# A change to a kernel

A Trainium2 kernel in raw Bass. Each change is traced through the code before it is run; then its result is given, and at the end why.

## The inputs

From the reference program:

~~~python
kernel_name = 'mk_adj_ffn_d1_adj_r2_2ec9cd'
~~~

The reference program's inputs, by name, type and shape:

~~~text
x: float32 [4096, 128]
adj: int32 [4096, 4096]
L0_gnn_inlayer2: float32 [4096, 128]
L0_gnn_W: float32 [128, 128]
L0_gnn_b: float32 [128]
L0_gnn_w1: float32 [128]
L0_gnn_b1: float32 [1]
L0_gnn_w2: float32 [128]
L0_gnn_b2: float32 [1]
L0_ffn_gate_w: float32 [128, 8]
L0_ffn_gate_b: float32 [8]
L0_ffn_W1: float32 [8, 128, 256]
L0_ffn_b1: float32 [8, 256]
L0_ffn_W2: float32 [8, 256, 128]
L0_ffn_b2: float32 [8, 128]
~~~

## The kernel

This version passes the check below. Parts that the changes do not touch are left out, as marked.

~~~python
from contextlib import ExitStack
import concourse.bass as bass
from concourse import mybir
P = 128
ALU = mybir.AluOpType
ACT = mybir.ActivationFunctionType
F32 = mybir.dt.float32
F16 = mybir.dt.float16
U8 = mybir.dt.uint8
U32 = mybir.dt.uint32
I32 = mybir.dt.int32
AX_X = mybir.AxisListType.X
RMAX = bass.bass_isa.ReduceOp.max
SLOPE = 0.01
STEEP = 1.0 - SLOPE
LN_EPS = 1e-5
X_SCALE = 1024.0
W_SCALE = 256.0
C_SCALE = 64.0
ROUND = 2.0 ** 23
C_LIFT = 10.0
Y_LIFT = 8.25
BELOW = 1.0 - 2.0 ** -11
def gnn_moe_kernel(nc, x, adj, in2, gnn_w, gnn_b, gnn_w1, gnn_b1, gnn_w2, gnn_b2,
                   gate_w, gate_b, W1, b1, W2, b2, sorted_x, choice_y, out):
    N, D = x.shape
    E, _, H = W1.shape
    NK = N // P
    ST = 512
    NS = N // ST
    TS = ST // P
    Q = 4
    QJ = N // Q
    NB = QJ // P
    PR = 128
    NP = ST // PR
    PS_ = PR // 32
    SLOTS = 8
    STEPS = 8
    CR = 5
    FC = H // P
    LAG = 2
    RW = D + 4
    TW = 256
    TP = TW // P
    XR = 12
    YR = 12
    HR = 3
    HRD = 3
    GR = 3
    HEAD = 6
    CH = 4
    GROUP = ((0, CH * TS), (CH * TS, HEAD * TS), (HEAD * TS, HEAD * TS + TS), (HEAD * TS + TS, NK))
    NT = (2 * HEAD * ST + E * (TW - 1)) // TW
    STEPS_D = [(s, e) for s in range(HEAD, NS) for e in range(E)]
    ND = len(STEPS_D)
    NT1 = CH * ST * 2 // TW + E - 1
    FIRST = 6
    AIDED = 5
    ITEMS = [("dense", j) for j in range(FIRST)] + [("tile", t) for t in range(NT)] + [("dense", j) for j in range(FIRST, ND)]
    assert D == P and NS % 2 == 0 and FC == 2 and SLOTS == 2 * NP and TP == 2
    assert sorted_x.shape == (NT * TW, RW) and choice_y.shape == (2 * N + YR * TP * P, D)
    with ExitStack() as ctx:
        def sb(name, shape, dt=F32):
            return ctx.enter_context(nc.sbuf_tensor(name, shape, dt))
        def sem(name):
            return ctx.enter_context(nc.semaphore(name))
        bank = ctx.enter_context(nc.psum_tensor("bank", [P, 8, 512], F32))
        maskT = sb("maskT", [P, 2, ST // 32, NB, 32, 4], U8)
        mask = sb("mask", [P, SLOTS, PS_, QJ], U8)
        g_row = sb("g_row", [P, N])
        Y = sb("Y", [P, NK, D])
        x2 = sb("x2", [P, NK, D])
        share1 = sb("share1", [P, N])
        rows = sb("rows", [P, NK, RW])
        share3 = sb("share3", [P, N])
        c = sb("c", [P, CR, ST])
        w1h = sb("w1h", [P, E, H], F16)
        w1l = sb("w1l", [P, E, H], F16)
        w2hl = sb("w2hl", [P, E * FC, 2, D], F16)
        r_word = sb("r_word", [P, NK])
        halves_of = lambda w: w.bitcast(F16).rearrange("p (n v) -> p n v", v=2)
        g_hi, g_lo = (halves_of(g_row[:])[:, :, v] for v in (1, 0))
        r_hi, r_lo = (halves_of(r_word[:])[:, :, v] for v in (1, 0))
        c_hi, c_lo = (c[:].bitcast(F16).rearrange("p r (n v) -> p r n v", v=2)[:, :, :, v] for v in (1, 0))
        y_hi, y_lo = (Y[:].bitcast(F16)[:, :, v * D:v * D + D] for v in range(2))
# ... lines 87 to 126 left out
        all_rows = sb("all_rows", [P, D])
        oT = sb("oT", [P, ST])
        empty = sb("empty", [P, ST], F16)
        steep_e = sb("steep_e", [P, 1])
        all_h = sb("all_h", [P, D + 1], F16)
# ... lines 132 to 139 left out
        xs = sb("xs", [P, TS, D])
        xT = sb("xT", [P, 2, ST], F16)
        g_raw = [w[:].rearrange("p t d -> p (t d)") for w in (xs, xn2)]
        gate_sb = sb("gate_sb", [P, E])
# ... lines 144 to 160 left out
        def carve(words):
            at[0] += words
            return hid[:, at[0] - words:at[0]]
# ... lines 164 to 166 left out
        xtT = carve(2 * TW).bitcast(F16).rearrange("p (r v t) -> p r v t", r=2, v=2)
        hd = carve(GR * FC * ST).rearrange("p (r f t) -> p r f t", r=GR, f=FC)
        hw = HR * FC * TW // 2
        h = g_row[:, 0:2 * FC * TW].rearrange("p (r f t) -> p r f t", r=2, f=FC)
        hh, hl = (g_row[:, 2 * FC * TW + v * hw:2 * FC * TW + (v + 1) * hw].bitcast(F16).rearrange(
            "p (r f t) -> p r f t", r=HR, f=FC) for v in range(2))
        y_sb = Y[:].rearrange("p k d -> p (k d)")[:, 0:YR * TP * D].rearrange("p (r s d) -> p r s d", r=YR, s=TP)
        at32 = maskT[:].rearrange("p a b c d e -> p (a b c d e)").bitcast(F32)
        hdw = HRD * FC * ST // 2
        hdh, hdl = (at32[:, v * hdw:(v + 1) * hdw].bitcast(F16).rearrange("p (r f t) -> p r f t", r=HRD, f=FC) for v in range(2))
        yin = [w.rearrange("p (v t d) -> p v t d", v=2, t=TS) for w in
               [at32[:, 2 * hdw + 2 * ST * i:2 * hdw + 2 * ST * i + 2 * ST] for i in range(5)]
               + [Y[:].rearrange("p k d -> p (k d)")[:, YR * TP * D:YR * TP * D + 2 * ST]]]
        gr = share1[:, :]
        lg = gr[:, 0:256].rearrange("p (n e) -> p n e", e=E)
# ... lines 182 to 208 left out
        fill = share3[:, 0:YR * TP * RW].rearrange("p (n w) -> p n w", w=RW)
        xTd = [share3[:, w:w + ST].bitcast(F16).rearrange("p (v t) -> p v t", v=2) for w in (YR * TP * RW, 0, ST)]
        xT_of = lambda s: xT[:] if s < HEAD else xTd[s - HEAD]
        b2_raw = gr[0:1, 3072:3072 + E * D]
        b2_low = share3[0:1, YR * TP * RW:YR * TP * RW + E * D // 2].bitcast(F16)
# ... lines 214 to 222 left out
        adj_in = [sem(f"adj_in{i}") for i in range(2)]
        adj_part = [sem(f"adj_part{i}") for i in range(8)]
        pool_const = sem("pool_const")
        pool_step = sem("pool_step")
        dve_const = sem("dve_const")
        brep_done = sem("brep_done")
        gc_done = sem("gc_done")
        S_step = sem("S_step")
        b2_in = sem("b2_in")
        b2_hi = sem("b2_hi")
        b2_lo = sem("b2_lo")
        b2_split = sem("b2_split")
        ranks_const = sem("ranks_const")
        fill_made = sem("fill_made")
        filled = sem("filled")
        g_copied = sem("g_copied")
        in2t_ready = sem("in2t_ready")
        in2t_act = sem("in2t_act")
        fcol_made = sem("fcol_made")
        pmax_ready = sem("pmax_ready")
        amax_ready = sem("amax_ready")
        bias_ready = sem("bias_ready")
        f1row_ready = sem("f1row_ready")
        grow_ready = sem("grow_ready")
        ru_exp = sem("ru_exp")
        mv1_ready = sem("mv1_ready")
        sd1_ready = sem("sd1_ready")
        nmrs_ready = sem("nmrs_ready")
        rs1_ready = sem("rs1_ready")
        S_ready = sem("S_ready")
        xin_made = sem("xin_made")
        all_ready = sem("all_ready")
        yf_made = sem("yf_made")
        yh_made = sem("yh_made")
        yl_first = sem("yl_first")
        yl_made = sem("yl_made")
        ghi_made = sem("ghi_made")
        glo_first = sem("glo_first")
        glo_made = sem("glo_made")
        w_step = sem("w_step")
        wsplit = sem("wsplit")
        gate_split = sem("gate_split")
        whi_made = sem("whi_made")
        b1_ready = sem("b1_ready")
        b1_copied = sem("b1_copied")
        dve_step = sem("dve_step")
        turned = sem("turned")
        c_ready = sem("c_ready")
        c_used = sem("c_used")
        oT_copied = sem("oT_copied")
        n_ready = sem("n_ready")
        post_step = sem("post_step")
        empty_ready = sem("empty_ready")
        mv2_ready = sem("mv2_ready")
        sd2_ready = sem("sd2_ready")
        rinv_ready = sem("rinv_ready")
        att_ready = sem("att_ready")
        xs_ready = sem("xs_ready")
        xn2_ready = sem("xn2_ready")
        xt_ready = sem("xt_ready")
        x2_kept = sem("x2_kept")
        nmr_ready = sem("nmr_ready")
        lgp_ready = sem("lgp_ready")
        lg_kept = sem("lg_kept")
        xld_ready = sem("xld_ready")
        xtok_ready = sem("xtok_ready")
        xtc_ready = sem("xtc_ready")
        lgd_ready = sem("lgd_ready")
        pr_ready = sem("pr_ready")
        sel_ready = sem("sel_ready")
        rank_ready = sem("rank_ready")
        slot_ready = sem("slot_ready")
        cw_ready = sem("cw_ready")
        expert_ready = sem("expert_ready")
        ids_moved = sem("ids_moved")
        sorted_in = [sem(f"sorted_in{v}") for v in range(2)]
        xt_in = [sem(f"xt_in{i}") for i in range(XR)]
        turned_x = sem("turned_x")
        xtT_ready = sem("xtT_ready")
        h_ready = sem("h_ready")
        gelu_done = sem("gelu_done")
        hh_done = sem("hh_done")
        hl_done = sem("hl_done")
        ffn2_done = sem("ffn2_done")
        y_done = sem("y_done")
        y_out = [sem(f"y_out{i}") for i in range(YR)]
        dh_ready = sem("dh_ready")
        dgelu_done = sem("dgelu_done")
        dhigh_done = sem("dhigh_done")
        dlow_done = sem("dlow_done")
        d2_done = sem("d2_done")
        dadded = sem("dadded")
        yin_in = [sem(f"yin_in{i}") for i in range(HEAD)]
        first_added = sem("first_added")
        out_added = sem("out_added")
        late_added = sem("late_added")
        late_out = sem("late_out")
        out_done = sem("out_done")
        def need(eng, s, v):
            if not (isinstance(v, int) and v <= 0):
                eng.wait_ge(s, v)
        def by_chunk(t):
            return t.rearrange("(q b a e) d -> q a b e d", q=Q, b=NB, a=32, e=4)
        dst_k = lambda t, q: t[32 * q:32 * q + 32].rearrange("a (b e) d -> a b (e d)", e=4)
        by_k = lambda t: t.rearrange("(p k) d -> p k d", p=P)
        adj_v = adj.rearrange("(t s i) (q j) -> t q i s j", s=ST // 32, i=32, q=Q)
        out_v = out.rearrange("(n t p) d -> n p t d", t=TS, p=P)
        sums = bank[:, 5:8:2, :].rearrange("p b (t c) -> p b t c", c=256)
        ROWS = (1, 2, 5, 6, 7, 4)
        AHEAD = 8
        TURN = (0, 1, 2, 5)
        HB = (2, 4)
        TX = 3
        EARLY = 2
        YB = (6, 1)
        HD = ((2, 3), (4, 0))
        CHOOSE = 12
        block = ctx.enter_context(nc.Block())
        @block.sync
        def _(sp):
            half = NK // 2
            sp.dma_start(W_sb[:], gnn_w).then_inc(small_in, 16)
            for v, src in enumerate((gnn_w1, gnn_w2)):
                sp.dma_start(w_col[:, v:v + 1], src.rearrange("(p a) -> p a", a=1)).then_inc(small_in, 16)
            for n in range(2):
                part = slice(n * half, (n + 1) * half)
                sp.dma_start(in2_j[:, part], by_k(in2)[:, part]).then_inc(in2_in[n], 16)
            sp.wait_ge(f1row_ready, NB)
            sp.dma_start(x2[:], x.rearrange("(n p) d -> p n d", p=P)).then_inc(xn_in, 16)
            sp.wait_ge(c_used, NK)
            sp.wait_ge(yh_made, NK // 4)
            sp.wait_ge(S_ready, 1)
            sp.wait_ge(adj_in[0], 64)
            sp.dma_start(w1raw, W1.rearrange("e d f -> d e f")).then_inc(w_in, 16)
            sp.dma_start(w2raw, W2.rearrange("e (c f) d -> f (e c) d", c=FC)).then_inc(w_in, 16)
            sp.dma_start(b2_raw, b2.rearrange("(a e) d -> a (e d)", a=1)).then_inc(b2_in, 16)
            sp.wait_ge(b2_lo, 1)
            sp.dma_start(b2hl[1:2], b2_low).then_inc(b2_split, 16)
            sp.wait_ge(fill_made, 1)
            sorted_p = sorted_x.rearrange("(n p) w -> p n w", p=P)
            for n0 in range(0, NT * TP, YR * TP):
                n1 = min(n0 + YR * TP, NT * TP)
                sp.dma_start(sorted_p[:, n0:n1], fill[:, 0:n1 - n0]).then_inc(filled, 16)
            def store_dense(s):
                sp.wait_ge(dadded, (s - HEAD + 1) * E)
                sp.dma_start(out_v[s], x2[:, s * TS:s * TS + TS, :]).then_inc(out_done, 16)
            for t in range(NT):
                if t == 0:
# ... lines 371 to 394 left out
        def _(pool):
# ... lines 396 to 415 left out
            pool.tensor_scalar(upper[:], lower[:], -1.0, 1.0, ALU.mult, ALU.add).then_inc(pool_step, 1)
            def load_adj(s, par):
                need(pool, turned, (s - 1) * NP)
                for q in range(Q):
                    pool.dma_start(mask[32 * q:32 * q + 32, par * NP:par * NP + NP].rearrange("a p s j -> a (p s) j"),
                                   adj_v[s, q]).then_inc(adj_in[par], 16)
            for n in range(2):
                part = slice(n * NB // 2, (n + 1) * NB // 2)
                for q in range(Q):
                    pool.dma_start(dst_k(x_j, q)[:, part],
# ... lines 426 to 434 left out
            def split(raw, hi, lo, done):
                n, splits[0] = splits[0], splits[0] + 1
                pool.tensor_scalar(raw, raw, W_SCALE, None, ALU.mult).then_inc(w_step, 1)
                pool.wait_ge(w_step, 2 * n + 1)
                pool.tensor_copy(hi, raw).then_inc(w_step, 1)
                pool.wait_ge(w_step, 2 * n + 2)
                pool.tensor_tensor(lo, raw, hi, ALU.subtract).then_inc(done, 1)
# ... lines 442 to 459 left out
            for q in range(1, NK // 4):
                pool.wait_ge(yh_made, q + 1)
                pool.tensor_tensor(y_lo[:, 4 * q:4 * q + 4], yf[:, 4 * q:4 * q + 4], y_hi[:, 4 * q:4 * q + 4],
                                   ALU.subtract).then_inc(yl_made, 1)
            for b in range(1, NB):
                pool.wait_ge(ghi_made, b + 1)
                part = slice(ST * b, ST * b + ST)
                pool.tensor_tensor(g_lo[:, part], g_raw[b % 2], g_hi[:, part], ALU.subtract).then_inc(glo_made, 1)
            load_adj(3, 1)
            def place_row(v, n):
                pool.indirect_dma_start(out=sorted_x, out_offset=bass.IndirectOffsetOnAxis(ap=slot_i[:, v, n:n + 1].bitcast(U32), axis=0),
                                        in_=rows[:, n], in_offset=None).then_inc(sorted_in[v], 16)
            def second_ids(r):
                n0, n1 = GROUP[r]
                pool.wait_ge(sorted_in[0], 16 * n1)
                pool.tensor_scalar(row_id[:, n0:n1], row_id[:, n0:n1], float(N), None, ALU.add)
                pool.tensor_copy(share[:, 0, n0:n1], share[:, 1, n0:n1]).then_inc(ids_moved, 1)
                pool.wait_ge(ids_moved, r + 1)
            def place_choice(t):
                pool.wait_ge(y_done, t + 1)
                for i in range(TP):
                    pool.indirect_dma_start(out=choice_y, out_offset=bass.IndirectOffsetOnAxis(ap=xt_id[:, t % XR, i, D:D + 1].bitcast(U32), axis=0),
                                            in_=y_sb[:, t % YR, i], in_offset=None).then_inc(y_out[t % YR], 16)
            def add_own(s):
                part = slice(s * TS, s * TS + TS)
                pool.wait_ge(att_ready, s + 1)
                if s == 0:
                    pool.wait_ge(xn_in, 16)
                pool.tensor_tensor(x2[:, part], x2[:, part], xs[:], ALU.add).then_inc(xs_ready, 1)
            def low_rows(s):
                part = slice(s * TS, s * TS + TS)
                pool.wait_ge(xtok_ready, s + 1)
                pool.tensor_tensor(rows16[:, part, D:2 * D], xn2[:], rows16[:, part, 0:D], ALU.subtract).then_inc(xld_ready, 1)
# ... lines 493 to 530 left out
        def _(act):
            small = [                     (b_col[:], gnn_b.rearrange("(p a) -> p a", a=1)),
                     (gb12[:, 0:1], gnn_b1.rearrange("(p a) -> p a", a=1).partition_broadcast(P)),
                     (gb12[:, 1:2], gnn_b2.rearrange("(p a) -> p a", a=1).partition_broadcast(P)),
                     (gate_sb[:], gate_w), (gateb_sb[:], gate_b.rearrange("(a e) -> a e", a=1).partition_broadcast(P)),
                     (b1_sb[:], b1.rearrange("e (c f) -> (e c) f", c=FC)),
                     ]
            for n, (dst, src) in enumerate(small):
                if len(src.shape) == 3:
                    src = src.rearrange("p a e -> p (a e)")
                act.dma_start(dst, src).then_inc(small_in if n < 1 else late_in, 16)
            act.wait_ge(dve_const, 1)
            in2T_t = in2T.rearrange("d (b e q a1 a0) -> d a0 e q b a1", a0=8, e=4, q=Q, b=NB)
            for b in range(NB):
                act.wait_ge(in2t_ready, b + 1)
                act.activation(in2T_t[:, b], bank[:, TURN[b % 4], :].rearrange("p (e q b a) -> p e q b a", e=4, q=Q, b=NB),
                               ACT.Copy).then_inc(in2t_act, 1)
            act.wait_ge(b1_ready, 1)
            act.activation(b1T[:], bank[:, 3, 0:E * FC], ACT.Copy).then_inc(b1_copied, 1)
            act.wait_ge(mv1_ready, 1)
            act.activation(sd1[:], mv1[:, :, 1], ACT.Sqrt, bias=eps[:]).then_inc(sd1_ready, 1)
            def normed(k0, k1):
                for k in range(k0, k1):
                    act.activation(xin[:, k], x_j[:, k], ACT.Identity, bias=nmrs[:, k:k + 1],
                                   scale=rs1[:, k:k + 1]).then_inc(xin_made, 1)
            act.wait_ge(nmrs_ready, 1)
            normed(0, NK // 2)
            act.wait_ge(bias_ready, 1)
            act.activation(r_col[:], f2_col[:], ACT.Exp, bias=bias_r[:], scale=-STEEP).then_inc(ru_exp, 1)
            act.activation(u_col[:], f2_col[:], ACT.Exp, bias=bias_u[:]).then_inc(ru_exp, 1)
            def g_part(b):
                act.wait_ge(f1row_ready, b + 1)
                if b == 2:
                    act.wait_ge(glo_first, 1)
                need(act, glo_made, b - 2)
                act.activation(g_raw[b % 2], bank[:, ROWS[b % len(ROWS)], :],
                               ACT.Exp, bias=bias_g[:], scale=STEEP).then_inc(grow_ready, 1)
                act.wait_ge(grow_ready, b + 1)
                act.activation(g_hi[:, ST * b:ST * b + ST], g_raw[b % 2], ACT.Copy, scale=BELOW).then_inc(ghi_made, 1)
            g_part(0)
            normed(NK // 2, NK)
            def post_a(s, par):
                act.wait_ge(c_used, s * NK + NK)
                act.activation(oT[:], bank[:, par, :], ACT.Copy).then_inc(oT_copied, 1)
                need(act, n_ready, s)
                act.activation(empty[:], bank[:, par, :], ACT.Relu, bias=ident[:, D - 1:D], scale=steep_e[:]).then_inc(empty_ready, 1)
            def post_b(s):
                if s < AIDED:
                    act.wait_ge(rinv_ready, s + 1)
                    need(act, xs_ready, s)
                    for t in range(TS):
                        ins = act.activation(xs[:, t], sums[:, t // 2, t % 2, 0:D], ACT.Identity, scale=rinv[:, t:t + 1])
                    ins.then_inc(att_ready, 1)
                    return
                act.wait_ge(xs_ready, s + 1)
                act.activation(x2[:, bass.ds(s * TS, TS), :], xs[:], ACT.Copy).then_inc(x2_kept, 1)
            def post_std(s):
                act.wait_ge(mv2_ready, s + 1)
                act.activation(sd2[:], mv2[:, :, 1], ACT.Sqrt, bias=eps2[:], scale=X_SCALE ** -2).then_inc(sd2_ready, 1)
            def post_c(s):
                if AIDED <= s < NS - 1:
                    act.wait_ge(x2_kept, s - AIDED + 1)
                need(act, xld_ready, s)
                act.wait_ge(nmr_ready, s + 1)
                for t in range(TS):
                    own = x2[:, s * TS + t] if s < AIDED else xs[:, t]
                    ins = act.activation(xn2[:, t], own, ACT.Identity, bias=nmr[:, t:t + 1], scale=rs2[:, t:t + 1])
                ins.then_inc(xn2_ready, 1)
                act.wait_ge(xn2_ready, s + 1)
                act.activation(rows16[:, s * TS:s * TS + TS, 0:D], xn2[:], ACT.Copy).then_inc(xtok_ready, 1)
            def post_d(s):
                act.wait_ge(xt_ready, s + 1)
                if s == HEAD:
                    act.wait_ge(b2_split, 16)
                if s == HEAD + 1:
                    act.wait_ge(filled, 48)
                act.activation(xT_of(s).rearrange("p v t -> p (v t)"), bank[:, 5, :].bitcast(F16), ACT.Copy).then_inc(xtc_ready, 1)
            def route_exp(r):
                n0, n1 = GROUP[r]
                act.wait_ge(lgd_ready, r + 1)
                act.activation(pr[:, n0:n1], lg[:, n0:n1], ACT.Exp).then_inc(pr_ready, 1)
            def gelu_dense(j):
                e = STEPS_D[j][1]
                for f in range(FC):
                    act.wait_ge(dh_ready, FC * j + f + 1)
                    need(act, dlow_done, j + 1 - GR)
                    act.activation(hd[:, j % GR, f], bank[:, HD[ITEMS.index(("dense", j)) % 2][f], :], ACT.Gelu,
                                   bias=b1T[:, FC * e + f:FC * e + f + 1], scale=1.0 / (X_SCALE * W_SCALE)).then_inc(dgelu_done, 1)
            def high_dense(j):
                act.wait_ge(dgelu_done, FC * (j + 1))
                need(act, d2_done, j + 1 - HRD)
                act.activation(hdh[:, j % HRD], hd[:, j % GR], ACT.Copy, scale=C_SCALE).then_inc(dhigh_done, 1)
            def supertile(s, first=False, last=False):
                par = s % 2
                for p in range(STEPS):
                    if first:
                        for k in range(AHEAD + 4 * p, min(AHEAD + 4 * p + 4, NK)):
                            act.activation(yf[:, k, 0:D - 1], x_j[:, k, 0:D - 1], ACT.Identity, bias=nmru[:, k:k + 1],
                                           scale=ru[:, k:k + 1]).then_inc(yf_made, 1)
                            if k % 4 == 3:
                                act.wait_ge(yf_made, k + 1 - AHEAD)
                                act.activation(y_hi[:, k - 3:k + 1], yf[:, k - 3:k + 1], ACT.Copy).then_inc(yh_made, 1)
                    if p == 0 and s in (CH + 1, HEAD + 1):
                        route_exp((s - CH - 1) // 2)
                    if p == 0 and not first:
                        post_a(s - 1, 1 - par)
                    if p == 2 and not first:
                        post_b(s - 1)
                    if p == 3 and not first:
                        post_std(s - 1)
                    if p == 4 and not first:
                        post_c(s - 1)
                    if p == 5 and not first:
                        post_d(s - 1)
                    if p == 6 and s == NS - 1:
                        act.wait_ge(turned, NS * NP)
                        act.wait_ge(c_ready, s * NK)
                        for j in range(EARLY):
                            gelu_dense(j)
                            high_dense(j)
                        route_exp(2)
                    if p == 1 and s == 2:
                        act.wait_ge(w_in, 32)
                        act.activation(w1h[:], w1raw, ACT.Copy, scale=W_SCALE).then_inc(whi_made, 1)
                        act.activation(w2hl[:, :, 0, :], w2raw, ACT.Copy, scale=W_SCALE).then_inc(whi_made, 1)
                        act.wait_ge(b2_in, 16)
                        act.activation(b2hl[0:1], b2_raw, ACT.Copy, scale=W_SCALE).then_inc(b2_hi, 1)
            act.wait_ge(yh_made, AHEAD // 4)
            supertile(0, first=True)
            for b in range(1, NB):
                g_part(b)
            for s in range(1, NS):
                supertile(s)
            post_a(NS - 1, 1)
            experts = []
            def copy_x(t):
                act.wait_ge(turned_x, t + 1)
                need(act, h_ready, t - 1)
                act.activation(xtT[:, t % 2].rearrange("p v t -> p (v t)"), bank[:, TX, 0:TW].bitcast(F16),
                               ACT.Copy).then_inc(xtT_ready, 1)
            def gelu(t):
                act.wait_ge(h_ready, t + 1)
                need(act, hl_done, t - 1)
                for f in range(FC):
                    ins = act.activation(h[:, t % 2, f], bank[:, HB[(FIRST + t) % 2], TW * f:TW * f + TW], ACT.Gelu,
                                         bias=b1T[:, bass.ds(experts[t] * FC + f, 1)], scale=1.0 / (X_SCALE * W_SCALE))
                ins.then_inc(gelu_done, 1)
            for i, (kind, m) in enumerate(ITEMS):
                if i < EARLY:
                    continue
                if (kind, m) == ("tile", 0):
                    act.wait_ge(expert_ready, 1)
                    copy_x(0)
                if kind == "tile":
                    experts.append(act.value_load(expert[0:1, m:m + 1], min_val=0, max_val=E - 1))
                    if m + 1 < NT:
                        copy_x(m + 1)
                    gelu(m)
                else:
                    gelu_dense(m)
                if i > EARLY and ITEMS[i - 1][0] == "dense":
                    high_dense(ITEMS[i - 1][1])
                if i == 3:
                    post_std(NS - 1)
                if i == 4:
                    post_c(NS - 1)
                if i == 7:
                    post_d(NS - 1)
                if i == CHOOSE:
                    route_exp(3)
            high_dense(ND - 1)
        @block.vector
        def _(dve):
            steps = [0, 0]
            def link(ins):
                steps[0] += 1
                ins.then_inc(dve_step, 1)
                dve.wait_ge(dve_step, steps[0])
# ... lines 709 to 722 left out
            mask32 = mask[:].rearrange("p r s j -> p r (s j)").bitcast(U32)
            def turn(n, p, par):
                if isinstance(n, int) and n == 0:
                    dve.wait_ge(adj_part[par * NP + p], 64)
                else:
                    dve.wait_ge(adj_in[par], 64 * n)
                dve.transpose(at32v[:, par, PS_ * p:PS_ * p + PS_, :].rearrange("p s w -> p (s w)"),
                              mask32[:, par * NP + p]).then_inc(turned, 1)
            def stats(k0, k1):
                for k in range(k0, k1):
                    ins = dve.bn_stats(st1[:, k], x_j[:, k])
                return ins
# ... lines 735 to 774 left out
            def row_chunk(q):
                for k in range(4 * q, 4 * q + 4):
                    ins = dve.tensor_scalar(yf[:, k, 0:D - 1], x_j[:, k, 0:D - 1], mv1[:, k, 0:1], ru[:, k:k + 1],
                                            ALU.subtract, ALU.mult)
                link(ins)
                dve.tensor_copy(y_hi[:, 4 * q:4 * q + 4], yf[:, 4 * q:4 * q + 4]).then_inc(yh_made, 1)
# ... lines 781 to 783 left out
            dve.wait_ge(ghi_made, 1)
            dve.tensor_tensor(g_lo[:, 0:ST], g_raw[0], g_hi[:, 0:ST], ALU.subtract).then_inc(glo_first, 1)
            row_chunk(1)
            turn(0, 3, 0)
            POST = 3
            def post_a(s):
                dve.wait_ge(n_ready, s + 1)
                if s < NS - 1:
                    ins = dve.reciprocal(rinv[:].rearrange("p (b t) -> p b t", b=2), sums[:, :, :, D])
                else:
                    for b in range(2):
                        ins = dve.reciprocal(rinv[:, 2 * b:2 * b + 2], sums[:, b, :, D])
                ins.then_inc(rinv_ready, 1)
            def post_sum(s):
                dve.wait_ge(rinv_ready, s + 1)
                for t in range(TS):
                    own = x2[:, s * TS + t] if isinstance(s, int) else x2[:, bass.ds(s * TS + t, 1), :].squeeze(1)
                    ins = dve.scalar_tensor_tensor(xs[:, t], sums[:, t // 2, t % 2, 0:D], rinv[:, t:t + 1],
                                                   own, ALU.mult, ALU.add)
                ins.then_inc(xs_ready, 1)
            def post_b(s, n):
                if n == 0:
                    dve.wait_ge(xs_ready, s + 1)
                    for t in range(TS):
                        ins = dve.bn_stats(st2[:, t], x2[:, s * TS + t] if s < AIDED else xs[:, t])
                    ins.then_inc(post_step, 1)
                if n == 1:
                    for t in range(TS):
                        ins = dve.bn_aggr(mv2[:, t], st2[:, t])
                    ins.then_inc(mv2_ready, 1)
                if n == 2:
                    dve.wait_ge(sd2_ready, s + 1)
                    dve.reciprocal(rs2[:], sd2[:]).then_inc(post_step, 1)
                if n == 3:
                    dve.scalar_tensor_tensor(nmr[:], mv2[:, :, 0], -1.0, rs2[:], ALU.mult, ALU.mult).then_inc(nmr_ready, 1)
            def post_c(s):
                part = slice(s * TS, s * TS + TS)
                dve.wait_ge(xtok_ready, s + 1)
                dve.tensor_tensor(rows16[:, part, D:2 * D], xn2[:], rows16[:, part, 0:D], ALU.subtract).then_inc(xld_ready, 1)
            def post_d(s):
                halves = bank[:, 7, 0:2 * TS * E].rearrange("p (t v e) -> p t v e", v=2, e=E)
                dve.wait_ge(lgp_ready, s + 1)
                dve.scalar_tensor_tensor(lgl[:], halves[:, :, 1], 1.0 / (X_SCALE * W_SCALE),
                                         gateb_sb[:].unsqueeze(1).to_broadcast([P, TS, E]),
                                         ALU.mult, ALU.add).then_inc(post_step, 1)
                dve.wait_ge(post_step, s * POST + POST)
                dve.scalar_tensor_tensor(lg[:, s * TS:s * TS + TS, :], halves[:, :, 0], 1.0 / (X_SCALE * W_SCALE),
                                         lgl[:], ALU.mult, ALU.add).then_inc(lg_kept, 1)
            def route_a(r):
                n0, n1 = GROUP[r]
                dve.wait_ge(lg_kept, n1 // TS)
                L = lg[:, n0:n1, :]
                link(dve.tensor_reduce(rowv[:, 0, n0:n1], L, AX_X, ALU.max))
                tt(L, L, rowv[:, 0, n0:n1].unsqueeze(2).to_broadcast([P, n1 - n0, E]), ALU.subtract).then_inc(lgd_ready, 1)
            def route_b(r):
# ... lines 839 to 843 left out
                def mark(ins):
                    steps[0] += 1
                    ins.then_inc(dve_step, 1)
                    return steps[0]
# ... lines 848 to 891 left out
                if r == 1:
                    done = mark(dve.tensor_scalar(added, bank[:, 4, ST - E:ST], 1.0 / TW, 0.5 - 0.5 / TW, ALU.mult, ALU.add))
                    yield
                    dve.wait_ge(dve_step, done)
# ... lines 896 to 919 left out
                    done = mark(dve.scalar_tensor_tensor(place[:, n0:n1, :], over, float(TW), ranks, ALU.mult, ALU.add))
                else:
                    done = mark(dve.tensor_scalar(tcount, bank[:, 4, ST - E:ST], 1.0 / TW, 0.5 - 0.5 / TW, ALU.mult, ALU.add))
                    yield
                    dve.wait_ge(dve_step, done)
# ... lines 925 to 938 left out
                done = mark(tt(picked[:, :, n0:n1, :], sels[:, :, n0:n1, :],
                               place[:, n0:n1, :].unsqueeze(1).to_broadcast([P, 2, g, E]), ALU.mult))
                yield
                dve.wait_ge(dve_step, done)
                done = mark(dve.tensor_reduce(slot[:, :, n0:n1], picked[:, :, n0:n1, :], AX_X, ALU.add))
                yield
                dve.wait_ge(dve_step, done)
                dve.tensor_scalar(slot_i[:, :, n0:n1], slot[:, :, n0:n1], 0.0, None,
                                  ALU.add).then_inc(slot_ready, 1)
                if r == 0:
                    return
                dve.wait_ge(ranks_const, 1)
                numbers = tile_no[:].unsqueeze(2).to_broadcast([1, NT, E])
                yield
                tt(past[:], numbers, tend[0:1].unsqueeze(1).to_broadcast([1, NT, E]), ALU.is_ge)
                done = mark(tt(past2[:], numbers, tend2[0:1].unsqueeze(1).to_broadcast([1, NT, E]), ALU.is_ge))
                yield
                dve.wait_ge(dve_step, done)
                dve.tensor_reduce(tile_e, past, AX_X, ALU.add)
                done = mark(dve.tensor_reduce(tile_e2, past2, AX_X, ALU.add))
                yield
                dve.wait_ge(dve_step, done)
                done = mark(dve.scalar_tensor_tensor(tile_e, past[:, :, E - 1], -float(E), tile_e, ALU.mult, ALU.add))
                yield
                dve.wait_ge(dve_step, done)
                done = mark(tt(tile_e, tile_e, tile_e2, ALU.add))
                yield
                dve.wait_ge(dve_step, done)
                dve.tensor_scalar(expert[:], tile_e, float(E - 1), None, ALU.min).then_inc(expert_ready, 1)
            BN = (12, 13, 17, 18)
            TURNS = (4, 7, 21, 27)
            FIRST_TURNS = (15, 20, 24, 28)
            routers = [route_b(r) for r in range(4)]
            def supertile(s, first=False, last=False):
                par = s % 2
                for k in range(NK):
                    if k == 0:
                        dve.wait_ge(turned, (s + 1) * NP)
                    if k == 0:
                        dve.wait_ge(glo_first, 1)
                        need(dve, glo_made, 0 if first else NB - 1)
                    need(dve, c_used, s * NK + k - CR + 1)
                    if not first and k in (BN[1], BN[3]):
                        dve.wait_ge(post_step, (s - 1) * POST + (1 if k == BN[1] else 2))
                    dve.scalar_tensor_tensor(
                        c[:, (s * NK + k) % CR].rearrange("p (s i) -> p s i", i=32),
                        g_row[:, s * ST:s * ST + ST].rearrange("p (s i) -> p s i", i=32), r_word[:, k:k + 1],
                        at[:, par, :, k // 4, k % 4, :], ALU.max, ALU.mult).then_inc(c_ready, 1)
                    if s == 1 and k == 2:
                        mean_rows()
                    turns = FIRST_TURNS if first else TURNS
                    if k in turns and not last:
                        turn((s + 1) // 2, turns.index(k), 1 - par)
                    if not first and k == (6 if s <= AIDED else 8):
                        post_a(s - 1)
                    if s > AIDED and k == 10:
                        need(dve, x2_kept, s - 1 - AIDED)
                        post_sum(s - 1)
                    if not first and k in BN:
                        post_b(s - 1, BN.index(k))
                    if s > AIDED and k == 23:
                        post_c(s - 1)
                    if not first and k == (31 if s <= AIDED else 30):
                        post_d(s - 1)
                    if s == 2 and 16 <= k < 24:
                        v, q = (k - 16) // 4, k % 4
                        if v == 0:
                            raw, hi, lo = (w.rearrange("p a b -> p (a b)")[:, 512 * q:512 * q + 512] for w in (w1raw, w1h[:], w1l[:]))
                        else:
                            raw, hi, lo = (w[:, 4 * q:4 * q + 4] for w in (w2raw, w2hl[:, :, 0, :], w2hl[:, :, 1, :]))
                        dve.wait_ge(whi_made, v + 1)
                        ins = dve.scalar_tensor_tensor(lo, raw, W_SCALE, hi, ALU.mult, ALU.subtract)
                        if k % 4 == 3:
                            ins.then_inc(wsplit, 1)
                    if s == 2 and k == 26:
                        dve.wait_ge(b2_hi, 1)
                        dve.wait_ge(wsplit, 2)
                        dve.scalar_tensor_tensor(b2_low, b2_raw, W_SCALE, b2hl[0:1], ALU.mult, ALU.subtract).then_inc(b2_lo, 1)
                    if s in (CH + 1, HEAD + 1) and k == 0:
                        route_a((s - CH) // 2)
                    if s == CH + 1 and (2 <= k < 15 or k >= 17):
                        next(routers[0], None)
                    if last and (2 <= k < 9 or 12 <= k < 18):
                        next(routers[1], None)
                        if k != 2:
                            next(routers[1], None)
                    if last and k == NK - 1:
                        route_a(2)
            def mean_rows():
                dve.wait_ge(S_ready, 1)
                dve.wait_ge(pool_const, 1)
                link(dve.tensor_reduce(all_rows[:], bank[:, 3, :].rearrange("p (e d) -> p d e", d=D), AX_X, ALU.add))
                link(dve.tensor_scalar(all_rows[:], all_rows[:], ident[:, D - 1:D], None, ALU.mult))
                link(dve.tensor_copy(all_h[:, 0:D], all_rows[:]))
                dve.tensor_tensor(all_l[:, 0:D], all_rows[:], all_h[:, 0:D], ALU.subtract).then_inc(all_ready, 1)
            for s in range(NS):
                supertile(s, first=(s == 0), last=(s == NS - 1))
            def high(t):
                dve.wait_ge(gelu_done, t + 1)
                need(dve, ffn2_done, t + 1 - HR)
                dve.tensor_scalar(hh[:, t % HR], h[:, t % 2], C_SCALE, None, ALU.mult).then_inc(hh_done, 1)
            def low(t):
                dve.wait_ge(hh_done, t + 1)
                dve.scalar_tensor_tensor(hl[:, t % HR], h[:, t % 2], C_SCALE, hh[:, t % HR], ALU.mult,
                                         ALU.subtract).then_inc(hl_done, 1)
            def evict(t):
                dve.wait_ge(ffn2_done, t + 1)
                need(dve, y_out[t % YR], 16 * TP * (t // YR))
                for i in range(TP):
                    ins = dve.tensor_scalar(y_sb[:, t % YR, i], bank[:, YB[(FIRST + t) % 2], D * i:D * i + D],
                                            xt[:, t % XR, i, D + 1:D + 2], None, ALU.mult)
                ins.then_inc(y_done, 1)
            def low_dense(j):
                dve.wait_ge(dhigh_done, j + 1)
                dve.scalar_tensor_tensor(hdl[:, j % HRD], hd[:, j % GR], C_SCALE, hdh[:, j % HRD], ALU.mult,
                                         ALU.subtract).then_inc(dlow_done, 1)
            def add_dense(j):
                s, e = STEPS_D[j]
                dve.wait_ge(d2_done, j + 1)
                need(dve, dadded, j)
                if j % E == 0:
                    dve.wait_ge(cw_ready, j // E + 1)
                    dve.wait_ge(x2_kept, s + 1 - AIDED)
                for i in range(TS):
                    n = s * TS + i
                    ins = dve.scalar_tensor_tensor(x2[:, n], bank[:, YB[ITEMS.index(("dense", j)) % 2], D * i:D * i + D],
                                                   cw[:, n - HEAD * TS, e:e + 1], x2[:, n], ALU.mult, ALU.add)
                ins.then_inc(dadded, 1)
            def finish(item):
                if item[0] == "tile":
                    evict(item[1])
                else:
                    add_dense(item[1])
            for j in range(EARLY):
# ... lines 1073 to 1116 left out
        def _(pe):
# ... lines 1118 to 1122 left out
            def turn_in2(b):
                pe.wait_ge(in2_in[b // (NB // 2)], 16)
                need(pe, in2t_act, b - 3)
                for e in range(4):
                    ins = pe.transpose(bank[:, TURN[b % 4], P * e:P * e + P], in2_j[:, 4 * b + e], ident[:])
                ins.then_inc(in2t_ready, 1)
            in2T_i = in2T.rearrange("d (b e q a) -> d q b a e", b=NB, e=4, q=Q)
            def f_cols(k):
                return mm(bank[:, 4, 32 + 2 * k:34 + 2 * k], in2T[:, P * k:P * k + P], G12[:, 0:2],
                          start=True, stop=True)
            for b in range(NB):
                turn_in2(b)
            pe.wait_ge(in2t_act, NB)
            pe.wait_ge(g_copied, 1)
            for k in range(NK):
# ... lines 1138 to 1140 left out
            pe.transpose(bank[:, 3, 0:E * FC], b1_sb[:], ident[0:E * FC, 0:E * FC]).then_inc(b1_ready, 1)
            def f1_row(b):
                need(pe, grow_ready, b - len(ROWS) + 1)
                if b == ROWS.index(4):
                    pe.wait_ge(pmax_ready, 1)
                mm(bank[:, ROWS[b % len(ROWS)], :], G12[:, 0:1].to_broadcast([P, P]), in2T_i[:, b // 2, b % 2 * 4:b % 2 * 4 + 4],
                   start=True, stop=True).then_inc(f1row_ready, 1)
            for b in range(len(ROWS)):
                f1_row(b)
            def row_sum(n):
                pe.wait_ge(xin_made, 4 * n + 4)
                return mm(bank[:, 3, :], ones[:], xin[:, 4 * n:4 * n + 4].rearrange("p k d -> p (k d)"),
                          start=(n == 0), stop=(n == NK // 4 - 1))
            def post_a(s):
                pe.wait_ge(all_ready, 1)
                pe.wait_ge(oT_copied, s + 1)
                for t in range(TS):
                    mm(sums[:, t // 2, t % 2, 0:D + 1], oT[:, P * t:P * t + P], back[:, 0:D + 1], start=True, stop=False)
                    if t == 0:
                        pe.wait_ge(empty_ready, s + 1)
                    mm(sums[:, t // 2, t % 2, 0:D + 1], empty[:, P * t:P * t + P], all_h[:], start=False, stop=False)
                    ins = mm(sums[:, t // 2, t % 2, 0:D + 1], empty[:, P * t:P * t + P], all_l[:], start=False, stop=True)
                ins.then_inc(n_ready, 1)
            def post_b(s):
                pe.wait_ge(xld_ready, s + 1)
                dst = bank[:, 5, :].bitcast(F16)
                for v in range(2):
                    for t in range(TS):
                        col = v * ST + P * t
                        ins = pe.transpose(dst[:, col:col + P], rows16[:, s * TS + t, v * D:v * D + D], ident16[:])
                ins.then_inc(xt_ready, 1)
            def post_c(s):
                pe.wait_ge(gate_split, 1)
                pe.wait_ge(xtc_ready, s + 1)
                for t in range(TS):
                    dst = bank[:, 7, 2 * E * t:2 * E * t + 2 * E]
                    mm(dst, xT_of(s)[:, 0, P * t:P * t + P], gate_hl[:], start=True, stop=False)
                    ins = mm(dst[:, 0:E], xT_of(s)[:, 1, P * t:P * t + P], gate_hl[:, 0:E], start=False, stop=True)
                ins.then_inc(lgp_ready, 1)
            def rank(r):
# ... lines 1181 to 1189 left out
                for n in range(n1):
                    ins = mm(bank[:, 4, ST - E:ST], ones16[:], sel16[:, n, :], start=(n == 0), stop=(n == n1 - 1))
                ins.then_inc(rank_ready, 1)
            def gelu_of(item):
                if item[0] == "tile":
                    pe.wait_ge(gelu_done, item[1] + 1)
                else:
                    pe.wait_ge(dgelu_done, FC * (item[1] + 1))
            def added(item):
                if item[0] == "tile":
                    pe.wait_ge(y_done, item[1] + 1)
                else:
                    pe.wait_ge(dadded, item[1] + 1)
            def ffn1_dense(i, j):
                s, e = STEPS_D[j]
                if i >= 2:
                    gelu_of(ITEMS[i - 2])
                for f in range(FC):
                    wh, wl = w1h[:, e, P * f:P * f + P], w1l[:, e, P * f:P * f + P]
                    dst, x = bank[:, HD[i % 2][f], :], xT_of(s)
                    mm(dst, wh, x[:, 0], start=True, stop=False)
                    mm(dst, wh, x[:, 1], start=False, stop=False)
                    mm(dst, wl, x[:, 0], start=False, stop=True).then_inc(dh_ready, 1)
            def supertile(s, first=False, last=False):
                par = s % 2
                for k in range(NK):
                    if first and k == 0:
                        pe.wait_ge(yl_first, 1)
                    if first and k % 4 == 0:
                        need(pe, yl_made, k // 4)
                    pe.wait_ge(c_ready, s * NK + k + 1)
                    hi, lo = (w[:, (s * NK + k) % CR] for w in (c_hi, c_lo))
                    mm(bank[:, par, :], y_hi[:, k], hi, start=(k == 0), stop=False)
                    mm(bank[:, par, :], y_hi[:, k], lo, start=False, stop=False)
                    mm(bank[:, par, :], y_lo[:, k], hi, start=False, stop=(k == NK - 1)).then_inc(c_used, 1)
                    if first and 4 <= k < 8:
                        ins = row_sum(k)
                        if k == 7:
                            ins.then_inc(S_ready, 1)
                    if first and k in (17, 19):
                        f1_row((k - 5) // 2)
                    aided = s <= AIDED
                    if not first and k == (3 if aided else 4):
                        post_a(s - 1)
                    if not first and k == (25 if aided else 24):
                        post_b(s - 1)
                    if not first and k == (28 if aided else 27):
                        post_c(s - 1)
                    if last and k == 28:
                        pe.wait_ge(wsplit, 2)
                        pe.wait_ge(slot_ready, 2)
                        pe.wait_ge(xtc_ready, HEAD + 1)
                        ffn1_dense(0, 0)
                    if last and k == 30:
                        ffn1_dense(1, 1)
                    if s == CH + 1 and k == 15:
                        rank(0)
                    if last and k == 9:
                        rank(1)
            pe.wait_ge(b1_copied, 1)
            for n in range(4):
                row_sum(n)
            for s in range(NS):
                supertile(s, first=(s == 0), last=(s == NS - 1))
            pe.wait_ge(wsplit, 2)
            pe.wait_ge(b2_split, 16)
            pe.wait_ge(b2_hi, 1)
            experts = []
            def turn_x(t):
                pe.wait_ge(xt_in[t % XR], 16 * (t // XR + 1))
                if t == 0:
                    pe.wait_ge(dgelu_done, FC * (FIRST - 1))
                need(pe, xtT_ready, t)
                dst = bank[:, TX, 0:TW].bitcast(F16)
                for v in range(2):
                    for i in range(TP):
                        col = v * TW + P * i
                        ins = pe.transpose(dst[:, col:col + P], xt16[:, t % XR, i, v * D:v * D + D], ident16[:])
                ins.then_inc(turned_x, 1)
            w1h_, w1l_, w2_, b2_ = (w.rearrange("p a b -> p (a b)") for w in
                                    (w1h[:], w1l[:], w2hl[:].rearrange("p c v d -> p c (v d)"), b2hl[:].unsqueeze(1)))
            def ffn1(i, t):
                e = experts[t]
                pe.wait_ge(xtT_ready, t + 1)
                if i >= 2:
                    gelu_of(ITEMS[i - 2])
                for f in range(FC):
                    dst = bank[:, HB[i % 2], TW * f:TW * f + TW]
                    wh, wl = (w[:, bass.ds(e * H + P * f, P)] for w in (w1h_, w1l_))
                    mm(dst, wh, xtT[:, t % 2, 0], start=(f == 0), stop=False)
                    mm(dst, wh, xtT[:, t % 2, 1], start=False, stop=False)
                    ins = mm(dst, wl, xtT[:, t % 2, 0], start=False, stop=(f == 1))
                ins.then_inc(h_ready, 1)
# ... lines 1283 to 1317 left out
            def second(i):
                kind, m = ITEMS[i]
                if kind == "tile":
                    ffn2(i, m)
                else:
                    ffn2_dense(i, m)
            def next_tile(t):
                if t == 0:
                    pe.wait_ge(expert_ready, 1)
                experts.append(pe.value_load(expert[0:1, t:t + 1], min_val=0, max_val=E - 1))
                turn_x(t)
# ... lines 1329 to 1347 left out
_INS = ["x", "adj", "L0_gnn_inlayer2", "L0_gnn_W", "L0_gnn_b", "L0_gnn_w1", "L0_gnn_b1", "L0_gnn_w2", "L0_gnn_b2",
        "L0_ffn_gate_w", "L0_ffn_gate_b", "L0_ffn_W1", "L0_ffn_b1", "L0_ffn_W2", "L0_ffn_b2"]
def kernel(**inputs):
# ... lines 1351 to 1355 left out
    for name in _INS:
        a = np.ascontiguousarray(inputs[name])
        arrays[f"in_{name}"] = a
        args.append(nc.dram_tensor(f"in_{name}", a.shape, mybir.dt.from_np(a.dtype), kind="ExternalInput").ap())
    n, d = inputs["x"].shape
    sorted_x = nc.dram_tensor("sorted_x", (31 * 256, d + 4), F32, kind="Internal").ap()
    choice_y = nc.dram_tensor("choice_y", (2 * n + 24 * P, d), F32, kind="Internal").ap()
    out = nc.dram_tensor("out", inputs["x"].shape, F32, kind="ExternalOutput").ap()
# ... lines 1364 to 1367 left out
~~~

## The check

Each version is built for the chip and then run in the instruction-level simulator with its race detector on. The run must end, and the outputs must be finite and agree with the reference within bounds. A version can fail by a data race, a semaphore race, a deadlock, NaN or inf, wrong values, a read of memory that it has not written, or a refusal by the build. The simulator fills memory that was never written with NaN and refuses most reads of bytes that still belong to an earlier tile.

## Change 1, to the kernel above

~~~diff
--- before.py
+++ after.py
@@ -259,6 +259,7 @@
         ghi_made = sem("ghi_made")
         glo_first = sem("glo_first")
         glo_made = sem("glo_made")
+        gw_made = sem("gw_made")
         w_step = sem("w_step")
         wsplit = sem("wsplit")
         gate_split = sem("gate_split")
@@ -328,7 +329,8 @@
         adj_v = adj.rearrange("(t s i) (q j) -> t q i s j", s=ST // 32, i=32, q=Q)
         out_v = out.rearrange("(n t p) d -> n p t d", t=TS, p=P)
         sums = bank[:, 5:8:2, :].rearrange("p b (t c) -> p b t c", c=256)
-        ROWS = (1, 2, 5, 6, 7, 4)
+        ROWS = (1, 6, 5, 7, 4)
+        WORDS = (2, 6)
         AHEAD = 8
         TURN = (0, 1, 2, 5)
         HB = (2, 4)
@@ -567,7 +569,14 @@
                                ACT.Exp, bias=bias_g[:], scale=STEEP).then_inc(grow_ready, 1)
                 act.wait_ge(grow_ready, b + 1)
                 act.activation(g_hi[:, ST * b:ST * b + ST], g_raw[b % 2], ACT.Copy, scale=BELOW).then_inc(ghi_made, 1)
+            def g_words(s):
+                if s == 0:
+                    act.wait_ge(glo_first, 1)
+                need(act, glo_made, s)
+                need(act, c_ready, (s - 1) * NK)
+                act.activation(bank[:, WORDS[s % 2], :], g_row[:, ST * s:ST * s + ST], ACT.Copy).then_inc(gw_made, 1)
             g_part(0)
+            g_words(0)
             normed(NK // 2, NK)
             def post_a(s, par):
                 act.wait_ge(c_used, s * NK + NK)
@@ -577,6 +586,8 @@
             def post_b(s):
                 if s < AIDED:
                     act.wait_ge(rinv_ready, s + 1)
+                    if s == 0:
+                        act.wait_ge(glo_made, NB - 1)
                     need(act, xs_ready, s)
                     for t in range(TS):
                         ins = act.activation(xs[:, t], sums[:, t // 2, t % 2, 0:D], ACT.Identity, scale=rinv[:, t:t + 1])
@@ -630,6 +641,10 @@
                             if k % 4 == 3:
                                 act.wait_ge(yf_made, k + 1 - AHEAD)
                                 act.activation(y_hi[:, k - 3:k + 1], yf[:, k - 3:k + 1], ACT.Copy).then_inc(yh_made, 1)
+                    if first and p in (2, 4):
+                        g_part(p // 2)
+                    if p == STEPS - 1 and 1 <= s < NS - 1:
+                        g_words(s + 1)
                     if p == 0 and s in (CH + 1, HEAD + 1):
                         route_exp((s - CH - 1) // 2)
                     if p == 0 and not first:
@@ -657,8 +672,9 @@
                         act.activation(b2hl[0:1], b2_raw, ACT.Copy, scale=W_SCALE).then_inc(b2_hi, 1)
             act.wait_ge(yh_made, AHEAD // 4)
             supertile(0, first=True)
-            for b in range(1, NB):
+            for b in range(3, NB):
                 g_part(b)
+            g_words(1)
             for s in range(1, NS):
                 supertile(s)
             post_a(NS - 1, 1)
@@ -975,14 +991,13 @@
                     if k == 0:
                         dve.wait_ge(turned, (s + 1) * NP)
                     if k == 0:
-                        dve.wait_ge(glo_first, 1)
-                        need(dve, glo_made, 0 if first else NB - 1)
+                        dve.wait_ge(gw_made, s + 1)
                     need(dve, c_used, s * NK + k - CR + 1)
                     if not first and k in (BN[1], BN[3]):
                         dve.wait_ge(post_step, (s - 1) * POST + (1 if k == BN[1] else 2))
                     dve.scalar_tensor_tensor(
                         c[:, (s * NK + k) % CR].rearrange("p (s i) -> p s i", i=32),
-                        g_row[:, s * ST:s * ST + ST].rearrange("p (s i) -> p s i", i=32), r_word[:, k:k + 1],
+                        bank[:, WORDS[par], :].rearrange("p (s i) -> p s i", i=32), r_word[:, k:k + 1],
                         at[:, par, :, k // 4, k % 4, :], ALU.max, ALU.mult).then_inc(c_ready, 1)
                     if s == 1 and k == 2:
                         mean_rows()
@@ -1226,8 +1241,8 @@
                         ins = row_sum(k)
                         if k == 7:
                             ins.then_inc(S_ready, 1)
-                    if first and k in (17, 19):
-                        f1_row((k - 5) // 2)
+                    if first and k in (16, 27, 30):
+                        f1_row({16: 5, 27: 6, 30: 7}[k])
                     aided = s <= AIDED
                     if not first and k == (3 if aided else 4):
                         post_a(s - 1)
~~~

### Trace

1. Hunks in order.
   - New semaphore `gw_made`.
   - `ROWS` goes from six banks to (1, 6, 5, 7, 4). `WORDS = (2, 6)` is new.
   - ACT gains `g_words(s)`: it copies `g_row[:, ST*s:...]` (fp32) to bank 2 or 6 and increments `gw_made`. `g_words(0)` follows `g_part(0)`.
   - ACT `post_b(0)` gains a wait for `glo_made >= NB - 1`.
   - In ACT `supertile(0)`, `g_part(1)` runs at p=2 and `g_part(2)` at p=4. At p=7 of s=1..6, `g_words(s+1)` runs.
   - After supertile 0 the g_parts are 3..7, then `g_words(1)`.
   - DVE at k=0 waits for `gw_made >= s+1` instead of `glo_first` and `glo_made`. Its first operand becomes `bank[:, WORDS[par], :]`.
   - PE issues `f1_row(5)`, `(6)`, `(7)` at k=16, 27, 30 of supertile 0, instead of 6 and 7 at k=17, 19.

2. Sizes. The b and k constants fit N=4096: NK=32, NS=8, NB=8, NP=4. A bank holds 512 fp32, which equals ST, so one g slice fills one bank exactly.

3. Row banks. The prologue issues b=0..4 to banks 1, 6, 5, 7, 4, with `need(pe, grow_ready, b - 4)` at most 0.
   - `f1_row(5)` goes to bank 1 and waits for `grow_ready >= 1`, so `g_part(0)` has read it.
   - `f1_row(6)` goes to bank 6 and waits for 2, so `g_part(1)` has read it.
   - `f1_row(7)` goes to bank 5 and waits for 3, so `g_part(2)` has read it.
   - `ROWS.index(4)` is now 4, so the `pmax_ready` guard still covers the first row written to bank 4.

   All eight rows are issued, and SP's `f1row_ready >= NB` can be met.

4. Can PE and ACT block each other in supertile 0? PE at k=27 needs `g_part(1)` and at k=30 needs `g_part(2)`. ACT issues them at p=2 and p=4. They need `f1row_ready` 2 and 3, already given by the prologue, and `glo_first`. `need(act, glo_made, 0)` is skipped. Nothing there waits for c of later k. `g_part(3)` needs `glo_made >= 1`. Pool reaches that after the `y_lo` loop, which needs `yh_made` 8, all issued by DVE's chunks and ACT's supertile 0 beforehand. `g_part(7)` needs `glo_made` 5 and `f1row_ready` 8. No cycle.

5. Does `g_words(0)` block ACT too early? It waits for `glo_first`. DVE increments that after `dve.wait_ge(ghi_made, 1)`, which `g_part(0)` provides. The ACT work behind it is `normed(NK // 2, NK)`, giving `xin_made` 17..32. The printed readers of those are PE's `row_sum(4..7)` at k=4..7; the prologue `row_sum(0..3)` needs only 16. DVE's printed `row_chunk` uses `mv1` and `ru`, not xin. Some DVE and Pool setup lines are left out and are not guessed at.

6. Do the earlier `g_part(1)` and `g_part(2)` overwrite something live? They write `g_raw[1]` (xn2), `g_raw[0]` (xs) and g_row slices 1 and 2. `g_raw[0]`'s reader is DVE's `glo_first` operation, and `if b == 2: act.wait_ge(glo_first, 1)` holds the overwrite. The new ordering also puts them ahead of ACT's later reads of `x_j`. `x_j` has NK*D = 4096 words, and g_row also has 4096. xn2 has its own 512-word use. Nothing printed places x_j there.

7. Who writes the words before `g_words` reads them? Slice 0: g_hi by ACT, g_lo by DVE, closed by `glo_first`. Slice s: g_lo by Pool, where increment number s of `glo_made` is b=s. That gives s=1 needs 1, s=2 needs 2, s=7 needs 7. Pool itself waits for `ghi_made >= b+1`, so both halves are present.

8. Overwriting a words bank while DVE reads it.
   - `g_words(2)` at p=7 of s=1 writes bank 2, last read in supertile 0. `need(act, c_ready, 32)` covers all 32 reads.
   - `g_words(4)` waits for 96: supertiles 0 to 2 are done.
   - `g_words(7)` writes bank 6 after 192, which covers supertile 5.
   - `g_words(1)` skips the wait, but bank 6 had no DVE words before it. PE wrote row 6 there and ACT's `g_part(6)` read it, with self-waits on `grow_ready` 7 and 8 in between.

   At any time ACT writes the bank opposite to the one DVE reads, so no collision is left.

9. `gw_made` counts: one increment from each of `g_words(0)`, `g_words(1)`, then `g_words(2..7)` from s=1..6, eight in all. DVE's last wait is 8. A single engine increments it in order. Can DVE's supertile s+1 wait on ACT work that waits on s+1? Before p=7 of s, ACT waits mostly for stages of s-1, finished by PE, DVE and Pool within supertile s (`xt_ready` at k=25 or 24). For s=2, `w_in` needs `c_used` 32 and other first-supertile results. No loop.

10. Other users of banks 2 and 6. `TURN` uses bank 2 in the prologue, and ACT reads it before `g_words(0)`; PE's later row work follows `in2t_act >= NB`. `sums` covers banks 5 and 7 only. `HD[0]` is (2, 3): `ffn1_dense(0, 0)` comes at k=28 of s=7, after PE waited for c_ready 253, past every bank-2 read in s=6. `YB[0]` is bank 6. The bodies of ffn2 and ffn2_dense are left out, but they follow PE's s=7 loop, whose last wait is c_ready 256.

11. Bank 1 at s=1: PE starts accumulating there, and row 5 was in it. PE waits for c_ready 33, which DVE gives after gw_made 2, which follows `g_part(3..7)` on ACT. Banks 5 and 7 for `post_a(0)` are behind `oT_copied`, also after those g_parts. This replaces the order that DVE's old `glo_made` wait gave.

12. What else went with the removed DVE waits? They implied that Pool had finished reading xs and xn2. `post_b(0)` writes xs, and `act.wait_ge(glo_made, NB - 1)` now orders it; `post_c(0)` writes xn2 later on ACT. Pool's y_lo work is separately ordered by `need(pe, yl_made, k // 4)`, reaching 7, and SP's w1raw load waits for `c_used` 32. The later use of g_row as h, hh and hl follows gw_made 8 on DVE (for ACT's h through PE's `h_ready`), so g_row is free.

13. Legality and values. ACT writes fp32 to PSUM, which the Trainium skill's PSUM page permits. The DVE operation has one PSUM tensor input; `at` and `r_word` are in SBUF, within that page's limit of one. Does Copy keep the packed word? The word is a finite fp32: even g_hi 0x7BFF gives an exponent below 0xFF. The multiply by 1 is exact in fp32, and DVE already treated this word as fp32 for max and mult. Only subnormal words could differ, with negligible weight. One more semaphore stays under the 256 on the core, of which some are reserved.

14. Weighing. The riskiest new access is ACT overwriting the alternate words bank, closed by `need(act, c_ready, (s - 1) * NK)`. Next is the xs reuse, closed by the new `glo_made` wait. What remains is unseen setup code that might depend on ACT's second `normed` half or on six early rows. The forecast is that the version passes.

Verdict before the run: it passes the check (chance of passing: 85 in 100).

### Result

The version passed the check. It also gave the right result on a Trainium2 chip.

## Why change 1 passed

A near version failed with a data race:

~~~text
RaceCondition: Single-core race (core 0)
WRITE(xs) without proper synchronization with prior op READ(xs) which is Pool instruction #99, but this WRITE is only synchronized with Pool instructions through #98.
Prior Instruction I-298 :  PL TensorTensor wait:S[ghi_made]>=7 out=[dt.float16@g_row_set+6144:[[8192, 128], [2, 512]]] in=[dt.float32@xs_set:[[512, 128], [1, 512]], dt.float16@g_row_set+6145:[[8192, 128], [2, 512]]] op=AluOpType.subtract  update:S[glo_made]++1
[cut]
~~~

From that version to this one:

~~~diff
--- before.py
+++ after.py
@@ -587,4 +587,6 @@
                 if s < AIDED:
                     act.wait_ge(rinv_ready, s + 1)
+                    if s == 0:
+                        act.wait_ge(glo_made, NB - 1)
                     need(act, xs_ready, s)
                     for t in range(TS):
~~~

The place most easily broken is the reuse of `xs`. `g_raw[0]` is `xs`, and Pool reads it for even b in `pool.tensor_tensor(g_lo[:, part], g_raw[b % 2], ...)`. ACT's `post_b(0)` then writes `xs`.

Before the change, DVE's supertile 1 waited for `glo_made` 7 at k=0. `post_b(0)` inherited that order through `act.wait_ge(rinv_ready, s + 1)`. The change replaces DVE's wait by `gw_made`, and `g_words(1)` asks only for `glo_made` 1. ACT's strongest earlier wait is in `g_part(7)`: `need(act, glo_made, b - 2)`, which is 5.

The near version lacks only `act.wait_ge(glo_made, NB - 1)` in `post_b(0)`. Its message fits exactly. I-298 waits for `ghi_made` 7, so it is b=6, Pool instruction #99, reading `xs`. The write is ordered only through #98, which is b=5, the `glo_made` 5 that `g_part(7)` gives. The new wait for 7 covers b=6, and b=7 as well.

The new bank copies hold too. `need(act, c_ready, (s - 1) * NK)` lets ACT overwrite a words bank only after DVE's last read of it. The deciding rule comes from the code and the message: a wait that is removed takes with it every order others inherited through it and have from no other wait. The chip run also gave the right result.

The trace in hindsight. Step 12 decided the case: it listed what DVE's removed waits had implied, named Pool's reads of `xs`, and closed them by `act.wait_ge(glo_made, NB - 1)`, the very line whose absence raced in the near version. Steps 7 to 9 recount correctly: `g_words(s)` needs `glo_made` s, the bank waits are 32, 96 and 192 for s=2, 4 and 7, and `gw_made` reaches 8. Steps 5 and 6 rested partly on left-out setup lines, including where `x_j` lies; step 10 left the bodies of `ffn2` and `ffn2_dense` open; step 13's semaphore total was not formed. The passing run settles these doubts for this build.

To carry over. When a consumer's wait is replaced by a narrower one, list every buffer whose reuse on other engines was ordered through that wait. Compare the strongest count still inherited with the last reader's count, here 5 against b=6.
